# A change to a kernel

A Trainium2 kernel in raw Bass. Each change is traced through the code before it is run; then its result is given, and at the end why.

## The inputs

The reference program's inputs, by name, type and shape:

~~~text
L0_attn_x: float32 [4, 512, 128]
L0_attn_norm_w: float32 [128]
L0_attn_Wq: float32 [128, 128]
L0_attn_Wk: float32 [128, 128]
L0_attn_Wv: float32 [128, 128]
L0_attn_Wbeta: float32 [8, 128]
L0_attn_bbeta: float32 [8]
L0_attn_Wig: float32 [8, 128]
L0_attn_big: float32 [8]
L0_attn_Wog: float32 [8, 128]
L0_attn_bog: float32 [8]
L0_attn_Wout: float32 [128, 128]
L0_attn_bout: float32 [128]
L0_ffn_weight: float32 [128, 128]
L0_ffn_aux_weight1: float32 [128, 128]
L0_ffn_aux_weight2: float32 [128, 128]
L0_ffn_bias: float32 [128]
L1_attn_weight: float32 [2048, 128]
L1_ffn_router_w: float32 [128, 8]
L1_ffn_router_b: float32 [8]
L1_ffn_w1: float32 [8, 128, 512]
L1_ffn_b1: float32 [8, 512]
L1_ffn_w2: float32 [8, 512, 128]
L1_ffn_b2: float32 [8, 128]
L1_ffn_game_emb: float32 [8, 128]
L2_attn_w_qkv: float32 [128, 384]
L2_attn_wo: float32 [128, 128]
L2_attn_lambda_q1: float32 [8]
L2_attn_lambda_q2: float32 [8]
L2_attn_lambda_k1: float32 [8]
L2_attn_lambda_k2: float32 [8]
L2_attn_norm_w: float32 [16, 8]
L2_ffn_router_w: float32 [8, 128]
L2_ffn_w1: float32 [8, 128, 512]
L2_ffn_w2: float32 [8, 512, 128]
L3_attn_Wq: float32 [128, 128]
L3_attn_Wk: float32 [128, 128]
L3_attn_Wv: float32 [128, 128]
L3_attn_norm_w: float32 [8, 16]
L3_attn_Wo: float32 [128, 128]
L3_attn_bo: float32 [128]
L3_attn_diff_weight: float32 []
L3_ffn_gate_w: float32 [128, 8]
L3_ffn_w1: float32 [8, 128, 64]
L3_ffn_w2: float32 [8, 64, 128]
L3_ffn_w3: float32 [8, 128, 64]
~~~

## The kernel

This version passes the check below. Parts that the changes do not touch are left out, as marked.

~~~python
from contextlib import ExitStack
import numpy as np
import concourse.bass as bass
from concourse import mybir
F32 = mybir.dt.float32
F32R = mybir.dt.float32r
I32 = mybir.dt.int32
U32 = mybir.dt.uint32
BF16 = mybir.dt.bfloat16
ALU = mybir.AluOpType
ACT = mybir.ActivationFunctionType
AX = mybir.AxisListType.X
# ... lines 13 to 26 left out
class Signal:
    def __init__(self, nc, ctx, name):
        self.sem = ctx.enter_context(nc.semaphore(name))
        self.start = 0
    def at(self, n):
        return n + self.start
    def credit(self, eng):
        eng.sem_inc(self.sem, 1)
# ... lines 35 to 37 left out
class Chain:
    def __init__(self, eng, signal, base=0):
        self.eng, self.counted, self.base, self.n = eng, signal, base, 0
    def link(self, ins):
        self.n += 1
        ins.then_inc(self.counted.sem, 1)
        self.eng.wait_ge(self.counted.sem, self.counted.at(self.base + self.n))
# ... lines 45 to 90 left out
class Kernel:
# ... lines 92 to 105 left out
        self.psum = ctx.enter_context(nc.psum_tensor("psum", [P, 8, 512], F32))
# ... lines 107 to 237 left out
        S = self.norm
# ... lines 239 to 244 left out
        S = self.norm
# ... lines 246 to 250 left out
        S = self.norm
# ... lines 252 to 258 left out
        if kind not in self.parts:
# ... lines 260 to 280 left out
        S, banks = self.ahead, self.banks
# ... lines 282 to 302 left out
        S = self.ahead
# ... lines 304 to 310 left out
        S, rs = self.norm, self.rs
# ... lines 312 to 317 left out
        S, rs = self.norm, self.rs
# ... lines 319 to 326 left out
        S = self.norm
# ... lines 328 to 331 left out
        S, rs = self.norm, self.rs
# ... lines 333 to 346 left out
        S, rs = self.norm, self.rs
# ... lines 348 to 352 left out
        S = self.norm
# ... lines 354 to 362 left out
        S = self.norm
# ... lines 364 to 367 left out
    def norm_rows_done(self, eng, b):
        S = self.norm
        eng.wait_ge(S["rows"].sem, S["rows"].at(b + 1))
        if b:
            eng.wait_ge(S["rows_act"].sem, S["rows_act"].at(b))
# ... lines 373 to 375 left out
        S = self.norm
# ... lines 377 to 488 left out
    def gla(self):
        nc, a, X, nT, banks, psum = self.nc, self.a, self.X, self.nT, self.banks, self.psum
# ... lines 491 to 495 left out
        fetched = self.gla_w is not None
# ... lines 497 to 539 left out
        S = {n: self.semaphore_of(f"gla_{n}") for n in names + loop_names}
# ... lines 541 to 637 left out
        def need(eng, name, it, done):
            if not (isinstance(it.n, int) and it.n + done <= 0):
                eng.wait_ge(S[name].sem, it.n + S[name].at(done))
        def drive(eng, step):
            for b in range(B):
                step(0, b, True, False)
            with eng.Fori(1, TB - 1) as c:
# ... lines 645 to 882 left out
        PSUM = sb("PSUM", [P, M])
# ... lines 884 to 934 left out
        S = {n: self.semaphore_of(f"moe_{n}") for n in names}
# ... lines 936 to 941 left out
        at = 0
# ... lines 943 to 1367 left out
    def ffn3(self):
# ... lines 1369 to 1372 left out
        kept = self.f3kept
# ... lines 1374 to 1383 left out
        if not kept:
            FIX = self.scratch("f3fix", [P, 2, L], BF16, stage)
        S = {n: self.semaphore_of(f"f3_{n}") for n in "cols ct parts expand z tanh h".split()}
# ... lines 1387 to 1393 left out
        with nc.Block() as block:
            @block.sync
            def _(sp):
                if not asked:
                    self.load_f3(sp)
                if not kept:
# ... lines 1400 to 1406 left out
            def _(pool):
                pool.wait_ge(weights.sem, 48)
                pool.tensor_copy(SELB[:], self.f3sel[:]).then_inc(S["constants"].sem, 1)
                if not kept:
                    self.fill_fixed(pool, FIX)
            @block.tensor
            def _(pe):
# ... lines 1414 to 1449 left out
                if not kept:
# ... lines 1451 to 1472 left out
            def _(act):
                self.norm_root(act)
                act.preload_act_table(ACT.Exp)
                if not kept:
# ... lines 1477 to 1600 left out
        if not kept:
# ... lines 1602 to 1606 left out
    def diff_attention(self, kind):
        nc, a, X, N, nT, psum, banks = self.nc, self.a, self.X, self.N, self.nT, self.psum, self.banks
# ... lines 1609 to 1613 left out
        rows = 6 * dims
        DV = 2 * dims
        W = DV + 1
        GROUP = {2: 2, 3: 1}[kind]
        groups = items // GROUP
        per_bg = per_b // GROUP
        copies = (((0, (0, 1, 2)), (1, (3, 5)), (2, (4,))), ((0, (2, 3, 4)), (1, (1, 5)), (2, (0,))))
        stage = ExitStack()
        def sb(name, shape, dt=F32):
            return self.sb(f"{name}_{kind}", shape, dt, stage)
        WQK = sb("WQK", [P, 2, P])
        WV = sb("WV", [P, C])
        WO = sb("WO", [P, C])
        NW = sb("NW", [P, C] if kind == 2 else [P, 1])
        MIX = sb("MIX", [P, 4])
        half_slots = slots // 2
        buffers = 2
        PART = sb("PART", [P, 2, 3, L], BF16)
        REST = sb("REST", [P, 2, L])
        QS = sb("QS", [P, buffers, 8, L], BF16)
        KM = sb("KM", [P, buffers, 8, half_slots, L], BF16)
        QM = sb("QM", [P, 2, stacks, L], BF16)
        MAXI = sb("MAXI", [P, 2, TB, 4])
        NM = sb("NM", [P, TB, stacks * P], BF16)
        EX = [half[:].rearrange("p (t j l) -> p t j l", t=TB, j=4) for half in self.BIG]
        self.held = [None, None]
        V = sb("V", [P, NT, C])
        VST = sb("VST", [P, 2, TB, 2, 32])
        OT = sb("OT", [P, L])
        OS = sb("OS", [P, 2, TB, 4 * per_b, W])
        INV = sb("INV", [P, TB, 4 * per_b])
        TMP = sb("TMP", [P, TB, 4 * per_b, DV])
        RM = sb("RM", [P, 3, NT * 16])
        ON = N
        own = TMP[:].rearrange("p t x d -> p (t x d)")[:, 0:TB * C]
        G = {2: 16, 3: 1}[kind]
        eps = 1e-6 if kind == 2 else float(np.finfo(np.float32).eps)
        ONT = V[:].rearrange("p t c -> p (t c)")
        TUNED = REST[:, 0, :].rearrange("p (t c) -> p t c", c=C)
        aux = [(WQK[:], f"wqk{kind}"), (WV[:], f"wv{kind}"), (WO[:], f"wo{kind}"), (NW[:], f"nw{kind}")]
        BO = None
        if kind == 2:
            LAM = sb("LAM", [P, 4, 8])
            LSC = sb("LSC", [P, 2, 8])
            LD = sb("LD", [P, 2])
            aux.append((LAM[:].rearrange("p a b -> p (a b)"), "lam"))
        else:
            BO = sb("BO", [P, C])
            aux += [(BO[:], "bo"), (MIX[:, 0:1], "dw")]
        scratch = self.parts_of(kind)
        names = ("qk_proj qk_high qk_rest qk_mid qk_low vproj vready lam_dot peak reduced high_neg negated placed "
                 "shifted score exp vstage value taken gathered kept post mixed weighed tuned").split()
        S = {n: self.semaphore_of(f"at_{n}") for n in names}
        aload = self.semaphore_of("stage_load")
        written = [self.semaphore_of(f"da_written{s}") for s in range(2)]
        stacked = [self.semaphore_of(f"da_stacked{h}") for h in range(4)]
        quarter = self.semaphore_of("da_first_quarter")
        filled = self.semaphore_of("da_filled")
        zeroed = self.semaphore_of("da_zeroed")
        fresh = self.norm["fresh"]
        step, root_in, root, ready, proj, turned, copied = (
            self.semaphore_of(f"out_{n}") for n in "step sqrt_in sqrt_out ready proj turned taken".split())
        fixed = self.fixed
        first = self.first_row
        def load(sp):
            for n, (dst, name) in enumerate(aux):
                sp.dma_start(dst, a[name]).then_inc((aload if n else first).sem, 16)
        def fill(pool):
            pool.memset(NM[:], 0.0)
            pool.memset(VST[:], 0.0).then_inc(filled.sem, 1)
            pool.wait_ge(filled.sem, filled.at(1))
            for n in range(2):
                at = 16 * (n % GROUP) + DV
                last = pool.memset(VST[:, n, :, :, at:at + 1], 1.0)
            last.then_inc(filled.sem, 1)
        def split_at(n):
            b, g = divmod(n, per_b)
            return b + 1 if g == {2: 2, 3: 0}[kind] and b + 1 < B else None
        PAIRED = {2: False, 3: False}[kind]
        PW = 2 if PAIRED else 1
# ... lines 1694 to 1707 stand in the diff
        AT_KEEP_ACT = AT_GATHER + 1
        def ended(n):
            return n // GROUP if n >= 0 and n % GROUP == GROUP - 1 else None
        ring = [("place", 0, s) for s in range(stacks)]
        for n in range(items):
            for i in range(16):
                ring.append(("score", n, i))
                if i in AT_PLACE and n + 1 < items:
                    ring.append(("place", n + 1, AT_PLACE.index(i)))
                if i == AT_GATHER and ended(n - 2) is not None:
                    ring.append(("gather", ended(n - 2), 0))
                if i in AT_PROJECT and split_at(n) is not None:
                    ring.append(("project", split_at(n), AT_PROJECT.index(i)))
        ring += [("gather", ended(n), 0) for n in (items - 2, items - 1) if ended(n) is not None]
        turn = {u: r for r, u in enumerate(ring)}
        RING = (5, 6, 7) if PAIRED else (5, 6, 7, 3)
        def bank_of(u):
            return banks[RING[turn[u] % len(RING)]]
        def peaks_at(p):
            return psum[:, p % PEAKS * PW:p % PEAKS * PW + PW, :]
        def where(n, j):
            b, g = divmod(n, per_b)
            slot = j % slots
            rows = slice(slot // half_slots * 64, slot // half_slots * 64 + 64)
            return rows, b % buffers, g * stacks + j // slots, slot % half_slots
        MAPS = {2: (0, 2, 1, 3), 3: (0, 1, 2, 3)}[kind]
        AT_TURN = (9, 10, 11)
        after = turn[("gather", groups - 1, 0)]
        spare = [i for i in RING if i not in (5, RING[after % len(RING)], RING[(after - 1) % len(RING)])]
        spare2 = [RING[(after + 1) % len(RING)], RING[(after + 2) % len(RING)]]
        OUT = [banks[i] for i in ((0, 1, spare2[0], spare2[1]) if kind == 2 else
                                  (3, 0, 1, 3) if PAIRED else (0, 1, 2, spare[0]))]
        def sums_of(part):
            return slice(0, (B - 1) * TB * G) if part == 0 else slice((B - 1) * TB * G, NT * G)
        def at_peak(name, n, i):
            return S[name].at(PK * n + i + 1)
        def at16(name, n, i):
            return S[name].at(16 * n + i + 1)
# ... lines 1746 to 1753 stand in the diff
                rows_out, rows_in = OS[:, b % 2, :, at:at + 4, :], turned_out[:, :, :, 16 * q:16 * q + W]
                if ACT_KEEPS:
                    last = eng.activation(rows_out, rows_in, ACT.Copy)
                else:
                    last = eng.tensor_copy(rows_out, rows_in)
            last.then_inc(S["kept"].sem, 1)
        with nc.Block() as block:
            @block.sync
            def _(sp):
                done = ("qk_high", "qk_mid", "qk_low")
                load(sp)
                for b in range(B):
                    for s in range(2):
                        for part, at in copies[s]:
                            sp.wait_ge(S[done[part]].sem, S[done[part]].at(2 * b + s + 1))
                            step = at[1] - at[0] if len(at) > 1 else 1
                            sp.dma_start(scratch[s, b, at[0]:at[-1] + 1:step].rearrange("c p t -> p c t"),
                                         PART[:, s, part].unsqueeze(1).broadcast_to([P, len(at), L])
                                         ).then_inc(written[s].sem, 16)
                    if b == 0:
                        sp.wait_ge(fixed.sem, fixed.at(32 * B))
                    for s in range(2):
                        sp.wait_ge(written[s].sem, written[s].at(16 * len(copies[s]) * (b + 1)))
                    for h in range(2):
                        if b >= buffers:
                            last = (b - buffers) * per_b + (h + 1) * per_b // 2 - 1
                            sp.wait_ge(S["score"].sem, at16("score", last, 15))
                        if b == 0 and h == 1:
                            sp.wait_ge(stacked[0].sem, stacked[0].at(16 * 2 * slots))
                        half = slice(4 * h, 4 * h + 4)
                        for j in range(slots):
                            to = slice(j * width, (j + 1) * width)
                            for s, dst in ((0, QS[to, b % buffers, half, :]), (1, KM[to, b % buffers, half, j % half_slots, :])):
                                src = scratch[s, b].rearrange("c (d k g) t -> k (c d) g t", k=slots, g=8)[j, :, half, :]
                                if b == 0 and h == 0 and s == 0:
                                    sp.dma_start(dst[:, 0:2], src[:, 0:2]).then_inc(quarter.sem, 16)
                                elif b or s == 0:
                                    sp.dma_start(dst, src).then_inc(stacked[b % 2 * 2 + h].sem, 16)
                        if b == 0 and h == 0:
                            for j in range(slots):
                                sp.dma_start(QS[j * width:(j + 1) * width, 0, 2:4, :],
                                             scratch[0, 0].rearrange("c (d k g) t -> k (c d) g t", k=slots, g=8)[j, :, 2:4, :]
                                             ).then_inc(stacked[0].sem, 16)
                if kind == 2:
                    self.load_f3(sp)
                if self.fetches:
                    sp.wait_ge(S["value"].sem, S["value"].at(items - 1))
                    for e in range(E):
                        self.fetch(sp, *self.fetches, e)
            @block.tensor
            def _(pe):
                def bank_free(u):
                    r = turn[u]
                    if r < len(RING):
                        return
                    user = ring[r - len(RING)]
                    if user[0] == "score":
                        pe.wait_ge(S["exp"].sem, at16("exp", user[1], user[2]))
                    elif user[0] == "place":
                        pe.wait_ge(S["shifted"].sem, S["shifted"].at(stacks * user[1] + user[2] + 1))
                    elif user[0] == "gather":
                        pe.wait_ge(S["kept"].sem, S["kept"].at(user[1] + 1))
                    else:
                        pe.wait_ge(S["qk_rest"].sem, S["qk_rest"].at(2 * user[1] + user[2] + 1))
                def project(b, s, out):
                    pe.matmul(out, WQK[:, s, :], nT[:, b * L:(b + 1) * L], start=True, stop=True
                              ).then_inc(S["qk_proj"].sem, 1)
                def peak(n, i):
                    qt, jp = divmod(i, 4 // PW)
                    if n == 0 and i == 0:
                        pe.wait_ge(quarter.sem, quarter.at(16 * 2 * slots))
                    if n == per_b // 4 and i == 0:
                        pe.wait_ge(stacked[0].sem, stacked[0].at(16 * 2 * slots))
                    if n and n % (per_b // 2) == 0 and i == 0:
                        b, h = divmod(2 * n // per_b, 2)
                        half = stacked[b % 2 * 2 + h]
                        pe.wait_ge(half.sem, half.at(16 * 2 * slots * (b // 2 + 1)))
                    if kind == 2 and i == 0 and n == 0:
                        pe.wait_ge(zeroed.sem, zeroed.at(slots))
                    if kind == 2 and i == 0 and n == per_b:
# ... lines 1834 to 1859 left out
                def value(n, c):
# ... lines 1861 to 1865 left out
                    for j in range(4):
                        last = pe.matmul(banks[4][32 * j:32 * j + 32, :], VST[:, n % 2, c, j // 2, :],
                                         EX[n % 2][:, c, j, :], start=c == 0 and n % GROUP == 0,
                                         stop=c == TB - 1 and ended(n) is not None)
# ... lines 1870 to 1928 left out
                for n in range(items):
                    for i in range(16):
                        for p in range(PK * n + LEAD, min(PK * (n + 1) + LEAD, PK * items)):
                            if AHEAD_OF[p - PK * n - LEAD] == i:
# ... lines 1933 to 1936 left out
                        if i == AT_GATHER and ended(n - 2) is not None:
                            gather(ended(n - 2))
                        if i in AT_PROJECT and split_at(n) is not None:
# ... lines 1940 to 1942 left out
                        values_at = AT_VALUE if n + 1 < items else AT_VALUE_LAST
# ... lines 1944 to 1953 left out
                if kind == 3:
                    gather(ended(items - 2))
                    project_out(2)
                    gather(ended(items - 1))
                else:
                    gather(ended(items - 1))
# ... lines 1960 to 1981 left out
            def _(act):
# ... lines 1983 to 2050 left out
                for n in range(items):
                    for i in range(16):
# ... lines 2053 to 2055 left out
                        if i == AT_TAKE and ended(n - 2) is not None:
                            take(ended(n - 2))
                        if ACT_KEEPS and i == AT_KEEP_ACT and ended(n - 2) is not None:
                            keep(act, ended(n - 2))
                        if i == AT_TAKE_LAST and n + 1 == items and ended(n - 1) is not None:
                            take(ended(n - 1))
                        if kind == 3 and n == items - 1 and i - 1 in AT_TURN:
                            copy_rows(AT_TURN.index(i - 1))
                        if split_at(n) is not None:
# ... lines 2065 to 2072 left out
                take(ended(items - 1))
                if ACT_KEEPS:
                    keep(act, ended(items - 1))
# ... lines 2076 to 2083 left out
            def _(dve):
# ... lines 2085 to 2100 left out
                def post(b, k):
# ... lines 2102 to 2106 left out
                    if k == 0:
                        dve.wait_ge(S["kept"].sem, S["kept"].at(per_bg * (b + 1)))
                    if 6 * b + k:
                        dve.wait_ge(S["post"].sem, S["post"].at(6 * b + k))
                    if k == 0:
                        ins = dve.reciprocal(inv, flat[:, :, DV])
                    elif k == 1:
                        ins = dve.tensor_scalar(odd, odd, MIX[:, 0:1], None, ALU.mult)
                    elif k == 2:
                        ins = dve.tensor_tensor(tmp, flat[:, :, 0:DV],
                                                inv.unsqueeze(2).broadcast_to([P, TB * 4 * per_b, DV]), ALU.mult)
                    elif k == 3:
                        ins = dve.tensor_tensor(ON[:, b * TB:(b + 1) * TB, :].rearrange("p t (h d) -> p (t h) d", d=DV),
                                                both[:, :, 0, :], both[:, :, 1, :], ALU.add)
                    elif k == 4:
                        on = ON[:, b * TB:(b + 1) * TB, :].rearrange("p t c -> p (t c)")
                        ins = dve.tensor_tensor(own, on, on, ALU.mult)
                    else:
                        ins = dve.tensor_reduce(RM[:, 0, b * TB * G:(b + 1) * TB * G],
                                                own.rearrange("p (x w) -> p x w", w=C // G), AX, ALU.add)
                    ins.then_inc(S["post"].sem, 1)
                def clear(j):
                    dve.memset(KM[j * width:(j + 1) * width, 0, :, 1 - j % half_slots, :], 0.0).then_inc(zeroed.sem, 1)
                def low(s):
                    dve.wait_ge(S["qk_mid"].sem, S["qk_mid"].at(s + 1))
                    dve.tensor_tensor(PART[:, s, 2, :], REST[:, s, :], PART[:, s, 1, :], ALU.subtract
                                      ).then_inc(S["qk_low"].sem, 1)
                ends = Chain(dve, step)
                def inverse(part):
                    own_sums = sums_of(part)
                    dve.wait_ge(S["post"].sem, S["post"].at(6 * (B - 1 + part)))
                    ends.link(dve.tensor_scalar(RM[:, 2, own_sums], RM[:, 0, own_sums], G / C, eps, ALU.mult, ALU.add))
                    dve.reciprocal(RM[:, 2, own_sums], RM[:, 2, own_sums]).then_inc(root_in.sem, 1)
                def scaled(b):
                    dve.wait_ge(S["tuned"].sem, S["tuned"].at(b + 1))
                    dve.wait_ge(S["vstage"].sem, S["vstage"].at(per_b * (b + 1)))
                    for t in range(TB):
                        rows = TUNED[:, t, :] if b + 1 == B else ON[:, b * TB + t, :]
                        ins = dve.tensor_tensor(
                            ONT[:, b * L:(b + 1) * L].rearrange("p (d h t) -> p t h d", d=8, t=TB)[:, t],
                            rows.rearrange("p (h d) -> p h d", d=8),
                            RM[:, 1, (b * TB + t) * G:(b * TB + t + 1) * G].unsqueeze(2).broadcast_to([P, G, C // G]),
                            ALU.mult)
                    ins.then_inc(ready.sem, 1)
                def mix_roots(part):
                    ends.link(dve.tensor_scalar(RM[:, 1, sums_of(part)], RM[:, 1, sums_of(part)], MIX[:, 1:2], None, ALU.mult))
                def settle(b):
                    dve.wait_ge(proj.sem, proj.at(b + 1))
                    if kind == 3:
                        for t in range(b * TB, (b + 1) * TB):
                            ins = dve.scalar_tensor_tensor(out=X[:, t, :], in0=OUT[b][:, (t - b * TB) * C:(t - b * TB + 1) * C],
                                                           scalar=RM[:, 1, t:t + 1], in1=X[:, t, :], op0=ALU.mult, op1=ALU.add)
                    else:
                        x = X[:, b * TB:(b + 1) * TB, :].rearrange("p t c -> p (t c)")
                        ins = dve.tensor_tensor(x, OUT[b], x, ALU.add)
                    ins.then_inc(fresh.sem, 1)
                def seen(b):
                    dve.wait_ge(fresh.sem, fresh.at(b + 1))
                    self.moments(dve, b)
                self.norm_rows(dve)
                if kind == 2:
                    clear(0)
                for s in range(2):
                    rest(0, s, banks[6 + s])
                for s in range(2):
                    low(s)
                dve.wait_ge(aload.sem, aload.at(16 * (len(aux) - 1)))
                if kind == 2:
                    mixed.link(dve.tensor_tensor(LSC[:], LAM[:, 0:2], LAM[:, 2:4], ALU.mult))
                    dve.tensor_reduce(LD[:], LSC[:], AX, ALU.add).then_inc(S["lam_dot"].sem, 1)
                    for j in range(1, slots):
                        clear(j)
                    dve.wait_ge(S["lam_dot"].sem, S["lam_dot"].at(2))
                    mixed.link(dve.tensor_tensor(MIX[:, 2:3], LD[:, 1:2], LD[:, 0:1], ALU.subtract))
                    mixed.link(dve.tensor_scalar(MIX[:, 0:1], MIX[:, 2:3], -0.8, None, ALU.add))
                    dve.tensor_scalar(NW[:], NW[:], 0.2, None, ALU.mult).then_inc(S["weighed"].sem, 1)
                else:
                    mixed.link(dve.tensor_scalar(MIX[:, 1:2], MIX[:, 0:1], -1.0, 1.0, ALU.mult, ALU.add))
                    mixed.link(dve.tensor_scalar(MIX[:, 0:1], MIX[:, 0:1], -1.0, None, ALU.mult))
                    self.norm_rows_done(dve, B - 1)
                    dve.tensor_scalar(WO[:], WO[:], NW[:, 0:1], None, ALU.mult)
                    dve.tensor_scalar(BO[:], BO[:], MIX[:, 1:2], None, ALU.mult).then_inc(S["weighed"].sem, 1)
                for p in range(LEAD):
# ... lines 2190 to 2197 stand in the diff
                        if i == AT_KEEP + 1 and n > per_b and (n - 1) % per_b == 0:
                            post((n - 1) // per_b - 1, 0)
                        if i == 1 and n > per_b + 2 and (n - 3) % per_b == 0:
                            post((n - 3) // per_b - 1, 5)
                        if split_at(n) is not None and 2 * i - 1 in AT_PROJECT:
                            b, s = split_at(n), AT_PROJECT.index(2 * i - 1)
                            rest(b, s, bank_of(("project", b, s)))
                inverse(0)
                dve.wait_ge(root.sem, root.at(1))
                if kind == 2:
                    for b in range(B - 1):
                        scaled(b)
                else:
                    dve.wait_ge(S["tuned"].sem, S["tuned"].at(B))
                    mix_roots(0)
                    settle(0)
                    settle(1)
                    seen(0)
                    keep(dve, ended(items - 2))
                    settle(2)
                if not ACT_KEEPS:
                    keep(dve, ended(items - 1))
                for k in range(6):
                    post(B - 1, k)
                inverse(1)
                if kind == 2:
                    settle(0)
                    dve.wait_ge(root.sem, root.at(2))
                    scaled(B - 1)
                    settle(1)
                    settle(2)
                    seen(0)
                    seen(1)
                else:
                    seen(1)
                    dve.wait_ge(root.sem, root.at(2))
                    mix_roots(1)
                settle(B - 1)
                seen(2)
                seen(B - 1)
                self.spread_of(dve)
            @block.gpsimd
            def _(pool):
                def low(b, s):
                    pool.wait_ge(S["qk_mid"].sem, S["qk_mid"].at(2 * b + s + 1))
                    pool.tensor_tensor(PART[:, s, 2, :], REST[:, s, :], PART[:, s, 1, :], ALU.subtract
                                       ).then_inc(S["qk_low"].sem, 1)
                def negate(n):
                    pool.wait_ge(S["reduced"].sem, at_peak("reduced", n, PK - 1))
                    if n:
                        pool.wait_ge(S["placed"].sem, S["placed"].at(stacks * n))
                    nm = NM[:].rearrange("p t (j w) -> p t j w", w=width)
                    pool.tensor_copy(nm[:, :, :, rows], MAXI[:, n % 2]).then_inc(S["high_neg"].sem, 1)
                    pool.wait_ge(S["high_neg"].sem, S["high_neg"].at(n + 1))
                    pool.tensor_tensor(nm[:, :, :, rows + 1], MAXI[:, n % 2], nm[:, :, :, rows], ALU.subtract
                                       ).then_inc(S["negated"].sem, 1)
                def values(n):
                    b, g = divmod(n, per_b)
                    if n >= 2:
                        pool.wait_ge(S["value"].sem, S["value"].at(n - 1))
                    if n == 0:
                        pool.wait_ge(S["vready"].sem, S["vready"].at(B))
                    src = V[:, b * TB:(b + 1) * TB, g * 2 * DV:(g + 1) * 2 * DV]
                    at = 16 * (n % GROUP)
                    pool.tensor_copy(VST[:, n % 2, :, :, at:at + DV], src.rearrange("p t (h d) -> p t h d", h=2)
                                     ).then_inc(S["vstage"].sem, 1)
                def weigh(b):
                    odd = INV[:].rearrange("p t (h i) -> p (t h) i", i=2)[:, :, 1]
                    pool.wait_ge(S["weighed"].sem, S["weighed"].at(1))
                    pool.wait_ge(S["post"].sem, S["post"].at(6 * b + 1))
                    pool.tensor_scalar(odd, odd, MIX[:, 0:1], None, ALU.mult).then_inc(S["post"].sem, 1)
                    pool.wait_ge(S["post"].sem, S["post"].at(6 * b + 2))
                    pool.tensor_tensor(TMP[:].rearrange("p t x d -> p (t x) d"),
                                       OS[:, b % 2].rearrange("p t x w -> p (t x) w")[:, :, 0:DV],
                                       INV[:].rearrange("p t x -> p (t x)").unsqueeze(2).broadcast_to(
                                           [P, TB * 4 * per_b, DV]), ALU.mult).then_inc(S["post"].sem, 1)
                def join(b):
                    s = slice(b * TB, (b + 1) * TB)
                    on = ON[:, s, :].rearrange("p t c -> p (t c)")
                    both = TMP[:].rearrange("p t (h i) d -> p (t h) i d", i=2)
                    pool.wait_ge(S["post"].sem, S["post"].at(6 * b + 3))
                    pool.tensor_tensor(ON[:, s, :].rearrange("p t (h d) -> p (t h) d", d=DV),
                                       both[:, :, 0, :], both[:, :, 1, :], ALU.add).then_inc(S["post"].sem, 1)
                    pool.wait_ge(S["post"].sem, S["post"].at(6 * b + 4))
                    pool.tensor_tensor(own, on, on, ALU.mult).then_inc(S["post"].sem, 1)
                def tune(b):
                    s = slice(b * TB, (b + 1) * TB)
                    to = TUNED if b + 1 == B else ON[:, s, :]
                    pool.wait_ge(S["post"].sem, S["post"].at(6 * b + (4 if b + 1 == B else 5)))
                    pool.tensor_tensor(to, ON[:, s, :], NW[:].unsqueeze(1).broadcast_to([P, TB, C]), ALU.mult
                                       ).then_inc(S["tuned"].sem, 1)
                def bias(b):
                    s = slice(b * TB, (b + 1) * TB)
                    pool.wait_ge(S["weighed"].sem, S["weighed"].at(1))
                    pool.tensor_tensor(X[:, s, :], X[:, s, :], BO[:].unsqueeze(1).broadcast_to([P, TB, C]), ALU.add
                                       ).then_inc(S["tuned"].sem, 1)
                fill(pool)
                negate(0)
# ... lines 2296 to 2301 stand in the diff
                        pool.memset(KM[n * width:(n + 1) * width, 1, :, 1 - n % half_slots, :], 0.0
                                    ).then_inc(filled.sem, 1)
                        pool.wait_ge(filled.sem, filled.at(3 + n))
                    if split_at(n) is not None:
                        for s in range(2):
                            low(split_at(n), s)
                    if kind == 2 and n > per_b + 2 and (n - 3) % per_b == 0:
                        tune((n - 3) // per_b - 1)
                    if n > per_b and (n - 1) % per_b == 0:
                        weigh((n - 1) // per_b - 1)
                    if n > per_b + 1 and (n - 2) % per_b == 0:
                        join((n - 2) // per_b - 1)
                    if kind == 3 and 1 <= n <= B:
                        bias(n - 1)
                if kind == 2:
                    pool.wait_ge(S["weighed"].sem, S["weighed"].at(1))
                    tune(B - 1)
        for n in ("qk_proj", "qk_high", "qk_rest", "qk_mid", "qk_low"):
            S[n].passed(2 * B)
        for n in ("vproj", "vready"):
            S[n].passed(B)
        if kind == 2:
            S["lam_dot"].passed(2)
        S["mixed"].passed(3 if kind == 2 else 2)
        for n in ("peak", "reduced"):
            S[n].passed(PK * items)
        for n in ("score", "exp"):
            S[n].passed(16 * items)
        for n in ("high_neg", "negated", "vstage", "value"):
            S[n].passed(items)
        for n in ("taken", "gathered", "kept"):
            S[n].passed(groups)
        for n in ("placed", "shifted"):
            S[n].passed(stacks * items)
        S["post"].passed(6 * B)
        S["weighed"].passed(1)
        S["tuned"].passed(B)
        for s in range(2):
            written[s].passed(16 * len(copies[s]) * B)
        for half in stacked:
            half.passed(16 * 2 * slots * B // 2)
        quarter.passed(16 * 2 * slots)
        filled.passed(2)
        if kind == 2:
            zeroed.passed(slots)
            filled.passed(slots)
        fixed.passed(32 * B)
        aload.passed(16 * (len(aux) - 1))
        first.passed(16)
        self.norm_passed()
        self.ahead_passed()
        step.passed(2 if kind == 2 else 4)
        root_in.passed(2)
        root.passed(2)
        if kind == 2:
            ready.passed(B)
        else:
            turned.passed(B)
            copied.passed(B)
        proj.passed(B)
        self.moments_passed()
        fresh.passed(B)
        stage.close()
    def attention1(self):
        nc, a, X, N, nT, psum, banks = self.nc, self.a, self.X, self.N, self.nT, self.psum, self.banks
        slots, width, rows = 2, 64, 48
        PAIRS = 6
        per_b = NH1 // slots
        items = B * per_b
        copies = (((0, (0, 1, 2)), (1, (3, 5)), (2, (4,))), ((0, (2, 3, 4)), (1, (1, 5)), (2, (0,))))
        stage = ExitStack()
        self.close_half()
        def sb(name, shape, dt=F32):
            return self.sb(f"{name}_1", shape, dt, stage)
        ORDER = sb("ORDER", [P, 2, P])
        WL = sb("WL", [P, NH1, P])
        PART = sb("PART", [P, 3, L], BF16)
        REST = sb("REST", [P, L])
        QS = sb("QS", [P, 2, per_b, L], BF16)
        KS = sb("KS", [P, 2, per_b, L], BF16)
# ... lines 2382 to 2392 left out
        S = {n: self.semaphore_of(f"at_{n}") for n in names}
        S |= {"rows_high": self.semaphore_of("f3_parts"), "rows_low": self.semaphore_of("at_vready"),
              "high": self.semaphore_of("moe_copied"), "low": self.semaphore_of("at_reduced"),
              "read": self.semaphore_of("at_kept")}
# ... lines 2397 to 2418 left out
        def pair_free(eng, n, kt):
            if TB * n + kt >= PAIRS:
                user, reader = divmod(TB * n + kt - PAIRS, TB)
                if reader == TB - 1:
                    eng.wait_ge(S["value"].sem, at2("value", user, 1))
                else:
                    eng.wait_ge(S["read"].sem, S["read"].at((TB - 1) * user + reader + 1))
# ... lines 2426 to 2517 left out
                            last.then_inc(S["read"].sem, 1)
# ... lines 2519 to 2784 left out
~~~

## The check

Each version is built for the chip and then run in the instruction-level simulator with its race detector on. The run must end, and the outputs must be finite and agree with the reference within bounds. A version can fail by a data race, a semaphore race, a deadlock, NaN or inf, wrong values, a read of memory that it has not written, or a refusal by the build. The simulator fills memory that was never written with NaN and refuses most reads of bytes that still belong to an earlier tile. The race detector takes semaphore waits and drains, with what follows from them, as order. Queue order serves between TensorE's matmuls and transposes, except in the row-tile case below; on another engine it does not order a compute instruction's write after an earlier compute instruction's read, whatever the distance. It also counts as data races, when nothing orders them, two engines on one PSUM bank and 32-partition quadrant, reads included; two matmuls from different row tiles of one tiling mode into one bank and quadrant; and two Pool instructions in which different Q7 cores both read or both write the same 16 partitions, the cores being counted from each operand's start partition. A wait on an engine's compute instruction covers its earlier compute instructions. Most reads of SBUF or PSUM bytes last written under another tensor's name are refused, padding included.

## Change 1, to the kernel above

~~~diff
--- before.py
+++ after.py
@@ -1694,14 +1694,14 @@
         PK = 16 // PW
         PEAKS = 2 if PAIRED else 3
         LEAD = 24 // PW
-        AHEAD_OF = {2: (0, 0, 1, 2, 3, 4, 5, 5, 7, 8, 9, 11, 11, 12, 13, 14), 3: (0, 1, 2, 3, 3, 4, 6, 6, 7, 8, 10, 10, 12, 12, 14, 14)}[kind]
+        AHEAD_OF = {2: (0, 0, 1, 2, 3, 4, 5, 5, 7, 8, 9, 11, 11, 12, 13, 14), 3: (0, 1, 2, 3, 4, 5, 6, 6, 8, 8, 10, 10, 11, 13, 13, 15)}[kind]
         AT_PLACE = {2: (9,), 3: (10, 12)}[kind]
-        AT_VALUE = {2: (4, 7, 11, 14), 3: (4, 8, 10, 14)}[kind]
+        AT_VALUE = {2: (4, 7, 11, 14), 3: (4, 7, 9, 14)}[kind]
         AT_VALUE_LAST = (1, 3, 5, 6)
         AT_VALUE_OWN = (9, 11, 14)
         AT_TAKE = 0
         AT_TAKE_LAST = 7
-        AT_GATHER = {2: 3, 3: 6}[kind]
+        AT_GATHER = {2: 3, 3: 5}[kind]
         AT_KEEP = 4
         AT_PROJECT = (3, 7)
         ACT_KEEPS = kind == 2
@@ -1746,8 +1746,10 @@
         def keep(eng, u):
             b, g = divmod(u, per_bg)
             eng.wait_ge(S["gathered"].sem, S["gathered"].at(u + 1))
-            if ACT_KEEPS and b >= 2 and g == 0:
+            if b >= 2 and g == 0:
                 eng.wait_ge(S["post"].sem, S["post"].at(6 * (b - 2) + 3))
+            if u and not ACT_KEEPS:
+                eng.wait_ge(S["kept"].sem, S["kept"].at(u))
             turned_out = bank_of(("gather", u, 0)).rearrange("p (t j s) -> p t j s", t=TB, j=4)
             for q in range(GROUP):
                 at = 4 * (GROUP * g + q)
@@ -2190,8 +2192,6 @@
                     reduce(*divmod(p, PK))
                 for n in range(items):
                     for i in range(8):
-                        if not ACT_KEEPS and i == AT_KEEP and ended(n - 2) is not None:
-                            keep(dve, ended(n - 2))
                         for p in range(PK * n + LEAD + i * PK // 8, PK * n + LEAD + (i + 1) * PK // 8):
                             if p < PK * items:
                                 reduce(*divmod(p, PK))
@@ -2296,6 +2296,8 @@
                 for n in range(items):
                     if n + 1 < items:
                         negate(n + 1)
+                    if not ACT_KEEPS and ended(n - 2) is not None:
+                        keep(pool, ended(n - 2))
                     values(n)
                     if kind == 2 and n < slots:
                         pool.wait_ge(S["vstage"].sem, S["vstage"].at(n + 1))
~~~

### Trace

1. The hunks, in order.
   - Hunk 1, kind 3 only: `AHEAD_OF` gets new slots for the peak matmuls, `AT_VALUE` goes from (4, 8, 10, 14) to (4, 7, 9, 14), and `AT_GATHER` from 6 to 5. This touches the TensorE issue order, the `ring` list and hence `bank_of`, `spare` and `OUT`.
   - Hunk 2, `keep`: the wait on `post` for `b >= 2 and g == 0` now applies to both kinds. A wait on `kept` at `u` is added when `ACT_KEEPS` is false (kind 3). The buffers are `OS` and the gather's PSUM bank.
   - Hunk 3: the VectorE call `keep(dve, ended(n - 2))` is removed from the item loop.
   - Hunk 4: the Pool queue gets `keep(pool, ended(n - 2))` for kind 3, between `negate(n + 1)` and `values(n)`.

2. Which branch runs on Pool? `ACT_KEEPS = kind == 2` is unchanged, so it is False for kind 3. The guard `not ACT_KEEPS and ended(n - 2) is not None` is therefore live for kind 3. `GROUP = {2: 2, 3: 1}[kind]` gives 1, so `ended(n)` is `n` for every n >= 0. At n = 2 the Pool loop calls `keep(pool, 0)`, at n = 3 `keep(pool, 1)`, and at the last n = items - 1 `keep(pool, items - 3)`. The call is reached on every build of kind 3 that has at least three items. The code's `ended(items - 2)` and `split_at` with `B` batches give more than that: `range(B - 1)`-like terms and `seen(2)` imply B = 4.

3. What are the operands of that instruction? In `keep`, with `eng = pool`, the else arm emits `eng.tensor_copy(rows_out, rows_in)`. `rows_out` is a slice of `OS`, made by `sb("OS", ...)`, so SBUF. `rows_in` is a slice of `turned_out`, which is `bank_of(("gather", u, 0))` rearranged. `bank_of` returns `banks[RING[turn[u] % len(RING)]]`, with `RING = (5, 6, 7, 3)`.

4. Is `banks[i]` PSUM? The lines that define `banks` are left out, but printed lines fix its memory. In `value`, `pe.matmul(banks[4][32 * j:32 * j + 32, :], ...)` names a `banks` entry as a matmul output. `project` writes `out` by `pe.matmul`, and for batches taken from the ring VectorE reads it by `rest(b, s, bank_of(("project", b, s)))`, so the ring's banks are matmul outputs also. The Trainium skill's PSUM page states that TensorE writes PSUM only. The allocation `self.psum = ctx.enter_context(nc.psum_tensor("psum", [P, 8, 512], F32))` has eight banks of 512 fp32, matching indices 0 to 7. A gather result in `banks[5]`, `[6]`, `[7]` or `[3]` is therefore PSUM.

5. Could the gather's bank be an SBUF alias instead? The bank is shared through the ring with "score" and "place" entries, whose reuse `pe` guards in `bank_free` with `S["exp"]`, `S["shifted"]` and `S["kept"]`. These are matmul destinations waiting for evacuation. The wait `eng.wait_ge(S["gathered"].sem, ...)` in `keep` is for the TensorE producer. No reading of the printed lines leaves the operand in SBUF.

6. May Pool read it? The PSUM page of the Trainium skill says GpSimd cannot touch PSUM, and that any GpSimd op with a PSUM operand fails the back end's verifier with "GPSIMD Instructions cannot access PSUM". The other printed Pool instructions agree with that: `negate` reads `MAXI` and writes `NM`, `values` reads `V` and writes `VST`, `bias` works on `X`, and `weigh` and `join` use `INV`, `OS`, `TMP` and `ON`. All of those with a printed allocation here come from `sb`. The moved copy would be the only one of them with a source in `banks`. The instruction is not legal for its engine.

7. Does the order of waits matter to the result before that? Suppose the instruction were accepted. At n = 2, Pool issues `negate(3)`, then waits on `gathered` at 1. Gather 0 is issued by TensorE in item 2 at i = 5. By then `place` for item 3 (i = 10) has not come, so TensorE does not need `negated` for 3 yet, and `values(2)` is needed only for value matmuls of item 2. The lines calling `value` are left out, so a cycle through `vstage` is not settled here.

8. The added `post` wait: `keep` for b = 2, g = 0 waits on `post` at 6 * 0 + 3. `weigh(0)` supplies counts 2 and 3. It runs on Pool at n = per_b + 1, where `(n - 1) % per_b == 0`, and the keep of u = 2 * per_b is called at n = 2 * per_b + 2, later in the queue. `post(0, 0)` on VectorE, still called at n = per_b + 1 and i = AT_KEEP + 1, waits on `kept` at per_bg. The keeps up to u = per_b - 1 are called on Pool by n = per_b + 1, ahead of `weigh(0)` in that trip. So this wait is met in order and closes.

9. The added `kept` wait: keep of u waits for `kept` at u, which keep u - 1 increments through `last.then_inc(S["kept"].sem, 1)`. For the tail, `keep(dve, ended(items - 2))` waits for `kept` at items - 2, supplied by Pool's last call, `keep(pool, items - 3)`. The counts join, and the total is groups, as `S[n].passed(groups)` for "kept" expects. The two engines' increments are ordered by this wait, so no semaphore race shows.

10. Hunk 1 on its own: `AHEAD_OF` for kind 3 still has 16 entries and PK = 16, nondecreasing. The gather at 5 shares no slot with `AT_PLACE = (10, 12)` or `AT_PROJECT = (3, 7)`, and `ring` is built from the same constants that drive the issue loop. `AT_GATHER` moves only the position of a ring entry, and every `turn` is recomputed. `AT_KEEP_ACT` is used only with `ACT_KEEPS`. Nothing there is met before step 6.

11. Weighing. The illegal operand is fixed at construction or compilation of the kernel, for every schedule, while any ordering question left in step 7 would need a run. The check builds each version before it simulates, so the Pool copy from a PSUM bank is met first. The forecast is that the build refuses the kernel because a GpSimd `tensor_copy` has its source in PSUM. What remains uncertain is only whether that check is applied to this instruction in the build used here; were it not, the deciding lines for the next outcome are among those left out.

Verdict before the run: the build refuses it (chance of passing: 3 in 100).

### Result

The version was refused by the build.

~~~text
ValueError: I-31477 (InstTensorCopy): ins[0], tensor 'psum', is in PSUM, which the Pool engine (nc.gpsimd) cannot read or write, and the compiler refuses it. Issue this instruction on nc.vector or nc.scalar, or give it a tensor in SBUF
  line 77, in <lambda>: lambda: k.ffn3(), lambda: k.diff_attention(3), lambda: k.ffn3()]
  line 2239, in diff_attention: @block.gpsimd
  line 2300, in _: keep(pool, ended(n - 2))
  line 1760, in keep: last = eng.tensor_copy(rows_out, rows_in)
~~~

## Trying a fix

Step 6 already found this fault: `keep(pool, ended(n - 2))` makes `InstTensorCopy` I-31477 on Pool with `ins[0]` in 'psum', at lines 2300 and 1760. The copy needs an engine that reads PSUM; ScalarE has the slot `AT_KEEP_ACT` and keeps the copy off VectorE's item loop.

~~~diff
--- before.py
+++ after.py
@@ -1744,5 +1744,5 @@
         def at16(name, n, i):
             return S[name].at(16 * n + i + 1)
-        def keep(eng, u):
+        def keep(eng, u, on_act=ACT_KEEPS):
             b, g = divmod(u, per_bg)
             eng.wait_ge(S["gathered"].sem, S["gathered"].at(u + 1))
@@ -1755,5 +1755,5 @@
                 at = 4 * (GROUP * g + q)
                 rows_out, rows_in = OS[:, b % 2, :, at:at + 4, :], turned_out[:, :, :, 16 * q:16 * q + W]
-                if ACT_KEEPS:
+                if on_act:
                     last = eng.activation(rows_out, rows_in, ACT.Copy)
                 else:
@@ -2058,6 +2058,6 @@
                         if i == AT_TAKE and ended(n - 2) is not None:
                             take(ended(n - 2))
-                        if ACT_KEEPS and i == AT_KEEP_ACT and ended(n - 2) is not None:
-                            keep(act, ended(n - 2))
+                        if i == AT_KEEP_ACT and ended(n - 2) is not None:
+                            keep(act, ended(n - 2), True)
                         if i == AT_TAKE_LAST and n + 1 == items and ended(n - 1) is not None:
                             take(ended(n - 1))
@@ -2297,6 +2297,4 @@
                     if n + 1 < items:
                         negate(n + 1)
-                    if not ACT_KEEPS and ended(n - 2) is not None:
-                        keep(pool, ended(n - 2))
                     values(n)
                     if kind == 2 and n < slots:
~~~

No Pool instruction then names a `banks` entry. For kind 3 ScalarE keeps at i = 6, after the gather at 5 and before the score at 9 that needs its bank. The `post` wait orders reuse of `OS`, and the `kept` wait orders the handover to VectorE's two tail keeps, so the total stays `groups`. The risk is a cycle or race through left-out ScalarE lines, or in the new slots of hunk 1, which the refusal hid; passing is more likely. Chance of passing: 80 in 100.

The patched version passed the check.

The run confirms that a ScalarE copy of the ring bank builds and passes with the new slots; it was not run on a chip. The patch cures the fault and gives up only the Pool placement. The forecast's "the score at 9 that needs its bank" does not hold in every item: where `split_at(n)` adds a project at 7, the fourth entry after the gather is the score at 8.

## Why change 1 failed

Whether an engine may take an operand depends on the memory that holds it, and no wait changes that. The rule is in the Trainium skill's PSUM page: GpSimd can neither read nor write PSUM, while VectorE and ScalarE can. Before the change, `keep(dve, ended(n - 2))` in the item loop gave the same `tensor_copy` line to VectorE, so its PSUM source was legal.

On a chip. The build refuses this version, so no program exists and nothing reaches a chip.

The trace in hindsight. The forecast was right, by the real cause. Steps 3, 4 and 6 decided it. Step 1 was wrong that hunk 1 touches `spare` and `OUT`: for kind 3 both follow from `after`, the turn of the last gather, which stays the last entry of a `ring` of unchanged length.

The lines defining `banks` are left out; the message settles that the source is PSUM, as steps 4 and 5 argued. Step 7 left open a wait cycle through Pool; that order was never run, because the build refused it and the patched version has no `keep` on Pool. The patched version keeps the new kind 3 constants of step 10 and both waits of hunk 2, and passes with them together.

To carry over. When a change moves a helper that evacuates a matmul result to another engine's queue, trace each operand back to its memory first: a Pool instruction may have none in PSUM, however its waits are arranged.
